# A change to a kernel

A Trainium2 kernel in raw Bass. Each change is traced through the code before it is run; then its result is given, and at the end why.

## The inputs

From the reference program:

~~~python
kernel_name = 'mk_pixart_seq_d2_seqx_r8_760e96'
_drawn_inputs = setup_inputs
~~~

## The kernel

This version passes the check below. Parts that the changes do not touch are left out, as marked.

~~~python
from contextlib import ExitStack
import numpy as np
import concourse.bass as bass
from concourse import mybir
F32 = mybir.dt.float32
F32R = mybir.dt.float32r
BF16 = mybir.dt.bfloat16
U8 = mybir.dt.uint8
ALU = mybir.AluOpType
ACT = mybir.ActivationFunctionType
AX_X = mybir.AxisListType.X
B, S, D = 64, 128, 128
SC = 77
H, HD = 16, 8
G = 4
NG = B // G
NT, NC = G * S, G * SC
F = 4 * D
# ... lines 19 to 24 stand in the diff
NVEC = 25
def for_groups(eng, body):
    body(0, 0)
    with eng.Fori(0, (NG - 2) // 2) as t:
        body(2 * t + 1, 1)
        body(2 * t + 2, 0)
    body(NG - 1, 1)
class Core:
    pass
def is_first(i):
    return isinstance(i, int) and i == 0
def is_last(i):
    return isinstance(i, int) and i == NG - 1
def wait_past(eng, sem, value, i, behind=0):
    if isinstance(value, int) and value <= 0:
        return
    eng.wait_ge(sem, value)
def setup_phase(nc, c, ins, ctx):
    s = lambda n: ctx.enter_context(nc.semaphore(n))
    loads = s("su_loads")
    zeroed, eyed, ready = s("su_zeroed"), s("su_eyed"), s("su_ready")
    psum_full, cond_t, silu_e, silu_d, copied = (s("su_psum_full"), s("su_cond_t"), s("su_silu_e"),
                                                 s("su_silu_d"), s("su_copied"))
    made, masks, mask_ps = s("su_made"), s("su_masks"), s("su_mask_ps")
    steps = s("su_steps")
    n_loads = [0]
    vec = lambda name, n=0: c.vec[:, c.vec_row[name] + n:c.vec_row[name] + n + 1]
    with nc.Block() as block:
        @block.sync
        def _(sp):
            def load(dst, src):
                sp.dma_start(dst, src).then_inc(loads, 16)
                n_loads[0] += 16
# ... lines 58 to 70 stand in the diff
                n = ins[name].shape[0] // 128
                load(c.vec_rows[first:first + n, :], ins[name].rearrange("(c p) -> c p", p=128))
            load(c.cos[:], ins["cos"])
            load(c.sin[:], ins["sin"])
            load(c.mask8[:].bitcast(mybir.dt.int32), ins["mask_SxS_bk0"])
            load(c.key8[0:B, :], ins["mask_BxS2_bf1"])
        @block.gpsimd
        def _(pool):
            nc.gpsimd.memset(c.eye[:], 0.0).then_inc(zeroed, 1)
            nc.gpsimd.memset(c.pick[:], 0.0).then_inc(zeroed, 1)
# ... lines 81 to 91 stand in the diff
            v.memset(c.mean[:], 1.0 / D)
# ... lines 93 to 108 stand in the diff
            v.tensor_scalar(c.key_rows[0:B, :], c.key8[0:B, :], -1.0, BIG, ALU.add, ALU.mult)
            v.tensor_scalar(c.cosq[:], c.cos[:], SCALE, None, ALU.mult)
            v.tensor_scalar(c.sinq[:], c.sin[:], SCALE, None, ALU.mult).then_inc(ready, 1)
            dve.wait_ge(psum_full, 1)
            v.tensor_copy(c.vec[:], c.ps_pj[1][:, 0:NVEC]).then_inc(cond_t, 1)
            v.tensor_copy(c.cond_t[:, 0, :], c.ps_pj[0][:, 0:B]).then_inc(cond_t, 1)
            dve.wait_ge(silu_e, 1)
            v.tensor_scalar(c.cond_t[:, 1, :], c.cond_t[:, 1, :], 1.0, None, ALU.add).then_inc(silu_d, 1)
            dve.wait_ge(silu_d, 1)
            v.reciprocal(c.cond_t[:, 1, :], c.cond_t[:, 1, :]).then_inc(silu_d, 1)
            dve.wait_ge(silu_d, 2)
            v.tensor_tensor(c.cond_t[:, 1, :], c.cond_t[:, 0, :], c.cond_t[:, 1, :], ALU.mult).then_inc(silu_d, 1)
            dve.wait_ge(mask_ps, 1)
            v.tensor_copy(c.mask_t[:], c.ps_mt16[:, 0:S])
            v.tensor_copy(c.key_bias[0:SC, :], c.ps_mt16[0:SC, S:S + B])
            for m in range(13):
                dve.wait_ge(made, m + 1)
                bias = c.vec[:, m:m + 1]
                v.tensor_scalar(c.mod[:, m, :], c.ps_pj[m % 2][:, 0:B], bias, None, ALU.add).then_inc(copied, 1)
            dve.wait_ge(copied, 13)
            for n, m in enumerate((1, 4, 7)):
                v.tensor_scalar(c.mod[:, m, :], c.mod[:, m, :], 1.0, vec("L0_xcond_norm%s_w" % "1c2"[n]), ALU.add, ALU.mult)
            v.tensor_scalar(c.mod[:, 9, :], c.mod[:, 9, :], 1.0, None, ALU.add)
            v.tensor_scalar(c.mod[:, 11, :], c.mod[:, 11, :], 1.0, None, ALU.add)
            dve.wait_ge(made, 14)
            v.tensor_scalar(c.bp[:], c.ps_pj[1][:, 0:1], vec("L1_xcond_bp"), None, ALU.add).then_inc(ready, 1)
        @block.scalar
        def _(act):
            a = nc.scalar
            act.wait_ge(loads, n_loads[0])
            for x in range(2):
                src = c.wqkv[:, D * x:D * x + D].rearrange("p (h t e) -> p h t e", t=2, e=4)
                dst = c.wrot[:, x, :].rearrange("p (h t e) -> p h t e", t=2, e=4)
                for t in range(2):
                    a.activation(dst[:, :, t, :], src[:, :, 1 - t, :], ACT.Copy)
            act.wait_ge(cond_t, 2)
            a.activation(c.cond_t[:, 1, :], c.cond_t[:, 0, :], ACT.Exp, scale=-1.0).then_inc(silu_e, 1)
        @block.tensor
        def _(pe):
            t = nc.tensor
            pe.wait_ge(loads, n_loads[0])
            pe.wait_ge(ready, 1)
            t.transpose(c.ps_pj[1][:, 0:NVEC], c.vec_rows[:], c.eye[0:NVEC, 0:NVEC])
            t.transpose(c.ps_pj[0][:, 0:B], c.cond[:], c.eye[0:B, 0:B]).then_inc(psum_full, 1)
            t.transpose(c.ps_mt16[:, 0:S], c.mask_nat[:], c.eye_bf[:])
            t.transpose(c.ps_mt16[0:SC, S:2 * S], c.key_rows[:], c.eye_bf[:]).then_inc(mask_ps, 1)
            pe.wait_ge(cond_t, 2)
            for m in range(13):
                if m == 9:
                    pe.wait_ge(silu_d, 3)
                if m >= 2:
                    pe.wait_ge(copied, m - 1)
                w = c.ada_w[:, D * m:D * m + D] if m < 9 else c.wss[:, (m - 9) // 2, D * ((m - 9) % 2):D * ((m - 9) % 2) + D]
# ... lines 162 to 168 stand in the diff
    turned_x, turned_c, kept_x, kept_c = s("ld_turned_x"), s("ld_turned_c"), s("ld_kept_x"), s("ld_kept_c")
    with nc.Block() as block:
        @block.sync
        def _(sp):
            def body(i, par):
                if not is_first(i) and not (isinstance(i, int) and i < 2):
                    sp.wait_ge(turned_c, i - 1)
                sp.dma_start(c.in_x[:, par], x[bass.ds(G * i, G)].rearrange("b s d -> s b d")).then_inc(came[par], 16)
                sp.dma_start(c.in_c[0:SC, par], ctx_in[bass.ds(G * i, G)].rearrange("b s d -> s b d")).then_inc(came[par], 16)
            body(0, 0)
            body(1, 1)
            with sp.Fori(1, NG // 2) as t:
                body(2 * t, 0)
                body(2 * t + 1, 1)
        def pairs(eng, body):
            body(0, 0, 0)
            body(1, 1, 0)
            with eng.Fori(1, NG // 2) as t:
                body(2 * t, 0, t)
                body(2 * t + 1, 1, t)
        @block.tensor
        def _(pe):
            def body(i, par, t):
# ... lines 192 to 195 left out
                for b in range(G):
                    m = nc.tensor.transpose(c.ps_st[par][:, S * b:S * b + S], c.in_x[:, par, b, :], c.eye[:])
                m.then_inc(turned_x, 1)
                for b in range(G):
                    m = nc.tensor.transpose(c.ps_nat[par][:, SC * b:SC * b + SC], c.in_c[0:SC, par, b, :], c.eye[0:SC, 0:SC])
# ... lines 201 to 203 left out
        def _(dve):
            def body(i, par, t):
                dve.wait_ge(turned_x, i + 1)
                nc.vector.tensor_copy(c.xt[:, bass.ds(NT * i, NT)], c.ps_st[par][:]).then_inc(kept_x, 1)
            pairs(dve, body)
        @block.scalar
        def _(act):
            def body(i, par, t):
                act.wait_ge(turned_c, i + 1)
                nc.scalar.activation(c.ct[:, bass.ds(NC * i, NC)], c.ps_nat[par][:, 0:NC], ACT.Copy).then_inc(kept_c, 1)
            pairs(act, body)
def norm_phase(nc, c, name, src, dst, n, factor, shift, ctx):
# ... lines 216 to 219 left out
    with nc.Block() as block:
        @block.tensor
        def _(pe):
            def centre(i, par):
                if not (isinstance(i, int) and i < 2):
                    pe.wait_ge(normed, i - 1)
                nc.tensor.matmul(c.ps_st[par][:, 0:w], c.centre[:], src[:, bass.ds(w * i, w)], start=True, stop=True).then_inc(centred, 1)
            def body(i, par):
                if not is_last(i):
# ... lines 229 to 243 left out
                if not (isinstance(i, int) and i < 2):
                    act.wait_ge(inverted, i - 1)
                nc.scalar.activation(c.sd[:, par, 0:w], c.ps_nat[par][:, 0:w], ACT.Sqrt, bias=c.eps[:]).then_inc(rooted, 1)
            for_groups(act, body)
        @block.vector
        def _(dve):
            def body(i, par):
                dve.wait_ge(rooted, i + 1)
                nc.vector.reciprocal(c.rs[:, par, 0:w], c.sd[:, par, 0:w]).then_inc(inverted, 1)
                dve.wait_ge(inverted, i + 1)
                nc.vector.tensor_tensor(c.xn[:, par, 0:w], c.ps_st[par][:, 0:w], c.rs[:, par, 0:w], ALU.mult).then_inc(normed, 1)
                dve.wait_ge(normed, i + 1)
                for b in range(G):
                    nc.vector.tensor_scalar(dst[:, bass.ds(w * i + n * b, n)], c.xn[:, par, n * b:n * b + n],
                                            c.mod[:, factor, bass.ds(G * i + b, 1)], c.mod[:, shift, bass.ds(G * i + b, 1)],
                                            ALU.mult, ALU.add)
            for_groups(dve, body)
def attention_phase(nc, c, name, ctx, *, nk, kv_src, wq, wk, wv, wo, rotate=False, q_bias=None,
                    k_bias=None, pair_mask=False, key_mask=False, gate=None, out_bias=None):
    s = lambda x: ctx.enter_context(nc.semaphore(name + x))
    pj_full = s("_pj_full")
# ... lines 265 to 273 stand in the diff
    st_full, exped, pv_done = s("_st_full"), s("_exped"), s("_pv_done")
    inverted, out_ready = s("_inverted"), s("_out_ready")
    wo_full, added = s("_wo_full"), s("_added")
# ... lines 277 to 283 stand in the diff
    uses = ([("q", wq, 0), ("q", c.wrot[:, 0, :], 1), ("k", wk, 0), ("k", c.wrot[:, 1, :], 1)] if rotate
            else [("q", wq, 0), ("k", wk, 0)])
    with nc.Block() as block:
        @block.tensor
        def _(pe):
            t = nc.tensor
            def bank_free(i, u, par):
                v = u - 2
                if v >= 0:
                    group, use = i, v
                else:
                    group, use = i - 1, v + NP
                if small(group) and group < 0:
                    return
                if use < NV:
                    pe.wait_ge(pj_read_v, NV * group + use + 1)
                else:
                    pe.wait_ge(pj_read_a, group + 1)
            def project(i, par, u):
                bank = c.ps_pj[(par * NP + u) % 2]
                bank_free(i, u, par)
                if u < NV:
                    kind, w, _ = uses[u]
                    src, width = src_of[kind]
                    m = t.matmul(bank[:, 0:width], w, src[:, bass.ds(width * i, width)], start=True, stop=True)
                else:
                    pe.wait_ge(kv_here, i + 1)
                    for b in range(G):
                        m = t.matmul(bank[0:nk, D * b:D * b + D], c.kv_now[:, nk * b:nk * b + nk], wv,
                                     start=b == 0, stop=b == G - 1, skip_group_check=True)
                m.then_inc(pj_full, 1)
# ... lines 315 to 328 stand in the diff
                                 start=False, stop=True, skip_group_check=True)
                if key_mask:
                    m = t.matmul(kept, c.eye_bf[:, bass.ds(G * i + j, 1)].broadcast_to([128, S]),
                                 c.key_rows[:].unsqueeze(1).broadcast_to([128, 4, nk]),
# ... lines 333 to 359 stand in the diff
                step = G * i + j
                pe.wait_ge(exped, 4 * step + hh + 1)
                if hh == 0:
                    pe.wait_ge(pj_read_a, i + 1)
                for g in range(4):
                    out = c.ps_pomt[32 * g:32 * g + 32, :]
                    t.matmul(out[:, 0:S], c.vz[0:nk, par, j, g, 32 * hh:32 * hh + 32], c.p[0:nk, hh, S * g:S * g + S],
                             start=hh == 0, stop=hh == 3, skip_group_check=True)
                for g in range(4):
                    out = c.ps_pomt[32 * g:32 * g + 32, :]
                    m = t.matmul(out[:, S:2 * S], c.ones_z[0:nk, hh, :], c.p[0:nk, hh, S * g:S * g + S],
                                 start=False, stop=hh == 3, skip_group_check=True)
                m.then_inc(pv_done, 1)
            def project_out(i, par):
                pe.wait_ge(out_ready, G * i + G)
                if not (small(i) and i < 1):
                    pe.wait_ge(added, N_ADD * i)
                t.matmul(c.ps_wo[:], wo, c.ot[:, par, :], start=True, stop=True).then_inc(wo_full, 1)
            def body(i, par):
                for j in range(G):
                    if j < G - 1:
                        nxt = lambda hh, j=j: scores(i, par, j + 1, hh)
                    elif is_last(i):
# ... lines 383 to 389 stand in the diff
                    for u in todo:
                        project(i + 1, 1 - par, u)
                    scores_t(i, par, j, 0)
                    nxt(2)
                    scores_t(i, par, j, 1)
                    values(i, par, j, 0)
                    nxt(3)
                    scores_t(i, par, j, 2)
                    values(i, par, j, 1)
                    scores_t(i, par, j, 3)
                    values(i, par, j, 2)
                    if j == 0 and not is_first(i):
                        project_out(i - 1, 1 - par)
                    values(i, par, j, 3)
            for u in range(NP):
                project(0, 0, u)
            for hh in range(4):
                scores(0, 0, 0, hh)
            for_groups(pe, body)
            project_out(NG - 1, 1)
        @block.vector
        def _(dve):
            v = nc.vector
            def take(i, par, u):
                kind, _, half = uses[u]
                width = src_of[kind][1]
                x = 0 if kind == "q" else 1
                bank = c.ps_pj[(par * NP + u) % 2]
# ... lines 418 to 425 stand in the diff
                                    bank[:].rearrange("p (r n) -> p r n", n=64),
                                    table[:].unsqueeze(1).broadcast_to([128, 8, 64]), ALU.mult).then_inc(pj_read_v, 1)
                elif x == 0:
                    v.tensor_scalar(c.whole[:, x, 0:width], bank[:, 0:width], q_bias, SCALE, ALU.add, ALU.mult).then_inc(pj_read_v, 1)
                else:
                    v.tensor_scalar(c.whole[:, x, 0:width], bank[:, 0:width], k_bias, None, ALU.add).then_inc(pj_read_v, 1)
            def maxima(step, j):
# ... lines 433 to 449 stand in the diff
                v.reciprocal(c.rden[:], c.ps_pomt[:, S:2 * S]).then_inc(inverted, 1)
                dve.wait_ge(inverted, step + 1)
                if j == 0 and not (small(i) and i < 2):
                    dve.wait_ge(wo_full, i - 1)
                v.tensor_tensor(c.ot[:, par, S * j:S * j + S], c.ps_pomt[:, 0:S], c.rden[:], ALU.mult).then_inc(out_ready, 1)
            def add_out(i):
                dve.wait_ge(wo_full, i + 1)
                if gate is None:
                    xs = c.xt[:, bass.ds(NT * i, NT)]
                    v.scalar_tensor_tensor(out=xs, in0=c.ps_wo[:], scalar=out_bias, in1=xs, op0=ALU.add, op1=ALU.add).then_inc(added, 1)
                else:
                    for b in range(G):
                        xs = c.xt[:, bass.ds(NT * i + S * b, S)]
                        v.scalar_tensor_tensor(out=xs, in0=c.ps_wo[:, S * b:S * b + S], scalar=c.mod[:, gate, bass.ds(G * i + b, 1)],
# ... lines 464 to 472 stand in the diff
                        add_out(i - 1)
                    normalise(i, par, j)
                    if key_mask and j == 0 and not is_last(i):
                        v.tensor_copy(c.bias_now[0:nk, 1 - par, :], c.key_bias[0:nk, bass.ds(G * (i + 1), G)]).then_inc(biased, 1)
            if key_mask:
# ... lines 478 to 483 stand in the diff
        @block.scalar
        def _(act):
            a = nc.scalar
            def split_high(i, par, x):
# ... lines 488 to 509 stand in the diff
                if not (small(step) and step < 1):
                    act.wait_ge(pv_done, 4 * (step - 1) + hh + 1)
                if key_mask and j == 0 and hh == 0:
                    act.wait_ge(biased, i + 1)
                bias = c.bias_now[0:nk, par, j:j + 1] if key_mask else 0.0
                a.activation(c.p[0:nk, hh, :], c.ps_st[hh % 2][0:nk, :], ACT.Exp, bias=bias).then_inc(exped, 1)
            def body(i, par):
                for j in range(G):
                    keep_max(G * i + j, j)
                    exponentials(i, par, j, 0)
                    exponentials(i, par, j, 1)
                    if not is_last(i):
# ... lines 522 to 534 stand in the diff
        def _(pool):
            def body(i, par):
# ... lines 537 to 569 stand in the diff
        return i // 2
    return (i - par) // 2
def mlp_phase(nc, c, ctx):
    s = lambda x: ctx.enter_context(nc.semaphore("mlp" + x))
    up_full, gelued, down_full, gated, added = s("_up_full"), s("_gelued"), s("_down_full"), s("_gated"), s("_added")
    NF = F // 128
    with nc.Block() as block:
        @block.tensor
        def _(pe):
            banks = [c.ps_nat[0], c.ps_nat[1], c.ps_st[0], c.ps_st[1]]
            def up(i, f):
                if not (isinstance(i, int) and i < 1):
                    pe.wait_ge(gelued, NF * (i - 1) + f + 1)
                nc.tensor.matmul(banks[f][:], c.w1[:, 128 * f:128 * f + 128], c.ht[:, bass.ds(NT * i, NT)], start=True, stop=True).then_inc(up_full, 1)
            def body(i, par):
                if not (isinstance(i, int) and i < 2):
                    pe.wait_ge(gated, G * (i - 1))
                for f in range(NF):
                    if not is_last(i):
                        up(i + 1, f)
                    pe.wait_ge(gelued, NF * i + f + 1)
                    m = nc.tensor.matmul(c.ps_pj[par][:], c.w2[:, f, :], c.hid[par][f], start=f == 0, stop=f == NF - 1)
# ... lines 592 to 596 left out
        def _(act):
            banks = [c.ps_nat[0], c.ps_nat[1], c.ps_st[0], c.ps_st[1]]
            def body(i, par):
                if not (isinstance(i, int) and i < 2):
                    act.wait_ge(down_full, i - 1)
                for f in range(NF):
                    act.wait_ge(up_full, NF * i + f + 1)
                    nc.scalar.activation(c.hid[par][f], banks[f][:], ACT.Gelu_apprx_tanh, bias=c.vec[:, c.vec_row["L0_xcond_mlp_b1"] + f:c.vec_row["L0_xcond_mlp_b1"] + f + 1]).then_inc(gelued, 1)
            for_groups(act, body)
        @block.vector
        def _(dve):
            def body(i, par):
# ... lines 609 to 611 left out
                for b in range(G):
                    nc.vector.tensor_scalar(c.xn[:, par, S * b:S * b + S], c.ps_pj[par][:, S * b:S * b + S], c.vec[:, c.vec_row["L0_xcond_mlp_b2"]:c.vec_row["L0_xcond_mlp_b2"] + 1],
# ... lines 614 to 616 left out
        def _(pool):
            def body(i, par):
                pool.wait_ge(gated, G * (i + 1))
                xs = c.xt[:, bass.ds(NT * i, NT)]
                nc.gpsimd.tensor_tensor(xs, xs, c.xn[:, par, :], ALU.add).then_inc(added, 1)
            for_groups(pool, body)
def store_phase(nc, c, out, ctx):
    s = lambda x: ctx.enter_context(nc.semaphore("out" + x))
    fetched, turned, copied = s("_fetched"), s("_turned"), s("_copied")
    stored = [s("_stored0"), s("_stored1")]
    with nc.Block() as block:
        @block.scalar
        def _(act):
            def body(i, par):
                if not (isinstance(i, int) and i < 2):
                    act.wait_ge(turned, i - 1)
                nc.scalar.activation(c.ot[:, par, :], c.xt[:, bass.ds(NT * i, NT)], ACT.Copy).then_inc(fetched, 1)
            for_groups(act, body)
        @block.tensor
        def _(pe):
            def body(i, par):
                pe.wait_ge(fetched, i + 1)
                if not (isinstance(i, int) and i < 2):
                    pe.wait_ge(copied, i - 1)
                for b in range(G):
                    m = nc.tensor.transpose(c.ps_st[par][:, S * b:S * b + S], c.ot[:, par, S * b:S * b + S], c.eye[:])
# ... lines 643 to 645 left out
        def _(dve):
            def body(i, par):
                dve.wait_ge(turned, i + 1)
                if not (isinstance(i, int) and i < 2):
                    dve.wait_ge(stored[par], 16 * pair_no(i, par))
                nc.vector.tensor_copy(c.in_x[:, par].rearrange("p b d -> p (b d)"), c.ps_st[par][:]).then_inc(copied, 1)
            for_groups(dve, body)
        @block.sync
        def _(sp):
            def body(i, par):
                sp.wait_ge(copied, i + 1)
                sp.dma_start(out[bass.ds(G * i, G)].rearrange("b s d -> s b d"), c.in_x[:, par]).then_inc(stored[par], 16)
            for_groups(sp, body)
            sp.wait_ge(stored[0], 16 * NG // 2)
            sp.wait_ge(stored[1], 16 * NG // 2)
def two_layers(nc, ins, out):
    with ExitStack() as ctx:
        c = Core()
        def sb(name, shape, dt=F32):
            return ctx.enter_context(nc.sbuf_tensor(name, shape, dt))
        c.xt = sb("xt", [D, B * S])
        c.ht = sb("ht", [D, B * S])
        c.ct = sb("ct", [D, B * SC])
        c.wqkv = sb("wqkv", [D, 3 * D])
        c.wrot = sb("wrot", [D, 2, D])
        c.w0 = sb("w0", [D, 5, D])
        c.w1 = sb("w1", [D, F])
        c.w2 = sb("w2", [128, F // 128, D])
        c.wq = sb("wq", [D, D])
        c.wkv = sb("wkv", [D, 2 * D])
        c.wp = sb("wp", [D, D])
        c.vec = sb("vec", [128, NVEC])
        c.bp = sb("bp", [128, 1])
        c.cos = sb("cos", [128, 64])
        c.sin = sb("sin", [128, 64])
        c.cosq = sb("cosq", [128, 64])
        c.sinq = sb("sinq", [128, 64])
        c.mask8 = sb("mask8", [S, S], U8)
        c.key8 = sb("key8", [128, SC], U8)
        c.mask_nat = sb("mask_nat", [S, S], BF16)
        c.mask_t = sb("mask_t", [S, S], BF16)
        c.key_bias = sb("key_bias", [128, B])
        c.bias_now = sb("bias_now", [128, 2, G])
# ... lines 689 to 697 stand in the diff
        c.ones_z = sb("ones_z", [128, 4, 32])
# ... lines 699 to 714 stand in the diff
                 [c.whole[:, 0], c.whole[:, 1], c.p[:, 2], c.p[:, 3]]]
        c.sq, c.sd, c.rs, c.xn = c.part[:, 0], c.part[:, 1], c.whole[:], c.p[:, 0:2]
        c.in_x = c.p[:, 0:2].rearrange("p a (b d) -> p a b d", d=D)
# ... lines 718 to 723 stand in the diff
        ps = lambda name, dt=F32: ctx.enter_context(nc.psum_tensor(name, [128, 512], dt))
        c.vec_row = VEC_ROW
        c.ps_nat = [ps("ps_nat0"), ps("ps_nat1")]
        c.ps_st = [ps("ps_st0"), ps("ps_st1")]
        c.ps_pj = [ps("ps_pj0"), ps("ps_pj1")]
        c.ps_pomt = ps("ps_pomt")
        c.ps_wo = ps("ps_wo")
        c.ps_mt16 = c.ps_wo[:].bitcast(BF16)
        setup_phase(nc, c, ins, ctx)
        load_phase(nc, c, ins["x"], ins["ctx_1024"], ctx)
        norm_phase(nc, c, "n1", c.xt, c.ht, S, 1, 0, ctx)
        attention_phase(nc, c, "sa", ctx, nk=S, kv_src=c.ht, wq=c.wqkv[:, 0:D], wk=c.wqkv[:, D:2 * D], wv=c.wqkv[:, 2 * D:3 * D],
                        wo=c.w0[:, 0, :], rotate=True, pair_mask=True, gate=2)
        norm_phase(nc, c, "n2", c.xt, c.ht, S, 4, 3, ctx)
        attention_phase(nc, c, "ca", ctx, nk=SC, kv_src=c.ct, wq=c.w0[:, 1, :], wk=c.w0[:, 2, :], wv=c.w0[:, 3, :], wo=c.w0[:, 4, :],
                        q_bias=0.0, k_bias=0.0, key_mask=True, gate=5)
        norm_phase(nc, c, "n3", c.xt, c.ht, S, 7, 6, ctx)
        mlp_phase(nc, c, ctx)
        norm_phase(nc, c, "n4", c.xt, c.ht, S, 9, 10, ctx)
        norm_phase(nc, c, "n5", c.ct, c.ct, SC, 11, 12, ctx)
        attention_phase(nc, c, "xa", ctx, nk=SC, kv_src=c.ct, wq=c.wq[:], wk=c.wkv[:, 0:D], wv=c.wkv[:, D:2 * D], wo=c.wp[:],
                        q_bias=c.vec[:, VEC_ROW["L1_xcond_bq"]:VEC_ROW["L1_xcond_bq"] + 1],
                        k_bias=c.vec[:, VEC_ROW["L1_xcond_bkv"]:VEC_ROW["L1_xcond_bkv"] + 1], out_bias=c.bp[:, 0:1])
        store_phase(nc, c, out, ctx)
def rope_tables():
    n = 64
    inv = 1.0 / 10000.0 ** (np.arange(0, HD, 2, dtype=np.float32) / HD)
# ... lines 751 to 753 left out
    sin[:, :HD // 2] *= -1
    return np.ascontiguousarray(np.tile(cos.T, (H, 1))), np.ascontiguousarray(np.tile(sin.T, (H, 1)))
_INS = ["x", "cond_1024", "ctx_1024", "mask_BxS2_bf1", "mask_SxS_bk0"] + ["L0_xcond_" + n for n in (
    "adaLN_W", "adaLN_b", "norm1_w", "qkv_W", "attn_out_W", "normc_w", "cq_W", "ck_W", "cv_W", "co_W", "norm2_w",
    "mlp_W1", "mlp_b1", "mlp_W2", "mlp_b2")] + ["L1_xcond_" + n for n in (
        "Wq", "bq", "Wkv", "bkv", "Wp", "bp", "Wss_q", "bss_q", "Wss_kv", "bss_kv")]
def kernel(**inputs):
# ... lines 761 to 775 left out
    out = nc.dram_tensor("out_0_dram", (B, S, D), F32, kind="ExternalOutput").ap()
# ... lines 777 to 779 left out
~~~

## The check

Each version is built for the chip and then run in the instruction-level simulator with its race detector on. The run must end, and the outputs must be finite and agree with the reference within bounds. A version can fail by a data race, a semaphore race, a deadlock, NaN or inf, wrong values, a read of memory that it has not written, or a refusal by the build. The simulator fills memory that was never written with NaN and refuses most reads of bytes that still belong to an earlier tile.

## Change 1, to the kernel above

~~~diff
--- before.py
+++ after.py
@@ -19,6 +19,10 @@
 EPS = 1e-5
 SCALE = 1.0 / float(np.sqrt(HD))
 BIG = 2.0 ** 126
+HIGH = ((0, 1, 2), (0, 3, 5))
+MID = ((3, 4), (1, 4))
+LOW = (5, 2)
+SLOTS = 8
 VEC_ROW = {"L0_xcond_adaLN_b": 0, "L1_xcond_bss_q": 9, "L1_xcond_bss_kv": 11, "L0_xcond_norm1_w": 13,
            "L0_xcond_normc_w": 14, "L0_xcond_norm2_w": 15, "L0_xcond_mlp_b2": 16, "L1_xcond_bq": 17, "L1_xcond_bp": 18,
            "L0_xcond_mlp_b1": 19, "L1_xcond_bkv": 23}
@@ -58,13 +62,18 @@
             load(c.cond[:], ins["cond_1024"])
             load(c.ada_w[:], ins["L0_xcond_adaLN_W"])
             load(c.wqkv[:], ins["L0_xcond_qkv_W"])
-            for n, name in enumerate(("attn_out_W", "cq_W", "ck_W", "cv_W", "co_W")):
-                load(c.w0[:, n, :], ins["L0_xcond_" + name])
+            for n, name in enumerate(("cq_W", "ck_W", "cv_W")):
+                load(c.w0[:, n + 1, :], ins["L0_xcond_" + name])
             load(c.w1[:], ins["L0_xcond_mlp_W1"])
             load(c.w2[:], ins["L0_xcond_mlp_W2"].rearrange("(f p) n -> p f n", p=128))
             load(c.wq[:], ins["L1_xcond_Wq"])
             load(c.wkv[:], ins["L1_xcond_Wkv"])
-            load(c.wp[:], ins["L1_xcond_Wp"])
+            load(c.wp_in[:], ins["L1_xcond_Wp"])
+            for dst, name in ((c.w0[:, 0, :], "L0_xcond_attn_out_W"), (c.w0[:, 4, :], "L0_xcond_co_W"), (c.wp[:], "L1_xcond_Wp")):
+                rows = ins[name].rearrange("(cc g e) n -> cc g e n", cc=2, g=4)
+                for g in range(4):
+                    for cc in range(2):
+                        load(dst[32 * g + 16 * cc:32 * g + 16 * cc + 16, :], rows[cc, g])
             load(c.wss[:, 0, :], ins["L1_xcond_Wss_q"])
             load(c.wss[:, 1, :], ins["L1_xcond_Wss_kv"])
             for name, first in c.vec_row.items():
@@ -81,11 +90,11 @@
             pool.wait_ge(zeroed, 2)
             nc.gpsimd.affine_select(out=c.eye[:], in_=c.eye[:], compare_op=ALU.not_equal, fill=1.0,
                                     base=0, pattern=[[-1, 128]], channel_multiplier=1).then_inc(eyed, 1)
-            for a in range(8):
+            for n, a in enumerate((0, 1, 2, 4, 5, 6)):
                 nc.gpsimd.affine_select(out=c.pick[:], in_=c.pick[:], compare_op=ALU.not_equal,
                                         fill=1.0, base=-16 * a, pattern=[[-1, 16]],
                                         channel_multiplier=1).then_inc(eyed, 1)
-                pool.wait_ge(eyed, a + 2)
+                pool.wait_ge(eyed, n + 2)
         @block.vector
         def _(dve):
             v = nc.vector
@@ -93,16 +102,15 @@
             v.memset(c.key_rows[:], 0.0)
             v.memset(c.eps[:], EPS)
             v.memset(c.vz[:], 0.0)
-            v.memset(c.hl_q[:, 3, :].bitcast(F32), 0.0)
-            v.memset(c.hl_k[:, 3, :].bitcast(F32), 0.0)
+            v.memset(c.parts[:], 0.0)
+            v.memset(c.nm[:], 0.0)
             v.memset(c.ones_z[:], 0.0).then_inc(steps, 1)
             dve.wait_ge(steps, 1)
             for hh in range(4):
                 v.memset(c.ones_z[:, hh, HD * hh:HD * hh + HD], 1.0)
-            dve.wait_ge(eyed, 9)
+            dve.wait_ge(eyed, 7)
             v.tensor_scalar(c.centre[:], c.eye[:], -1.0 / D, None, ALU.add)
             v.tensor_copy(c.eye_bf[:], c.eye[:])
-            v.tensor_copy(c.eye_r[:], c.eye[:])
             v.tensor_copy(c.head_sel[:], c.pick[:].unsqueeze(2).broadcast_to([128, H, S]))
             dve.wait_ge(loads, n_loads[0])
             v.tensor_scalar(c.mask_nat[:], c.mask8[:], -1.0, BIG, ALU.add, ALU.mult).then_inc(masks, 1)
@@ -162,7 +170,7 @@
                 t.matmul(c.ps_pj[m % 2][:, 0:B], w, c.cond_t[:, 0 if m < 9 else 1, :],
                          start=True, stop=True).then_inc(made, 1)
             pe.wait_ge(copied, 12)
-            t.matmul(c.ps_pj[1][:, 0:1], c.wp[:], vec("L1_xcond_bkv", 1), start=True, stop=True).then_inc(made, 1)
+            t.matmul(c.ps_pj[1][:, 0:1], c.wp_in[:], vec("L1_xcond_bkv", 1), start=True, stop=True).then_inc(made, 1)
 def load_phase(nc, c, x, ctx_in, ctx):
     s = lambda n: ctx.enter_context(nc.semaphore(n))
     came = [s("ld_came0"), s("ld_came1")]
@@ -265,9 +273,11 @@
     pj_read_v = s("_pj_read_v")
     pj_read_a = s("_pj_read_a")
     turned = s("_turned")
+    high, mid = s("_high"), s("_mid")
+    rest, low = s("_rest"), s("_low")
+    doubled = s("_doubled")
     biased = s("_biased")
     kv_here = s("_kv_here")
-    high, low = s("_high"), s("_low")
     stacked = [s("_stacked0"), s("_stacked1")]
     nat_full, maxed = s("_nat_full"), s("_maxed")
     max_split, max_turned, max_kept = s("_max_split"), s("_max_turned"), s("_max_kept")
@@ -277,7 +287,10 @@
     NV = 4 if rotate else 2
     NP = NV + 1
     wk_cols = G * nk
-    pitch = nk + nk % 2
+    pitch = nk
+    half = lambda hh: slice(64 * (hh % 2), 64 * (hh % 2) + 64)
+    pair = lambda hh, g: 4 * (hh // 2) + g
+    head = lambda hh, g: 2 * pair(hh, g) + hh % 2
     N_ADD = G if gate is not None else 1
     small = lambda i: isinstance(i, int)
     src_of = {"q": (c.ht, NT), "k": (kv_src, wk_cols), "v": (kv_src, wk_cols)}
@@ -315,14 +328,14 @@
             def scores(i, par, j, hh):
                 step = G * i + j
                 if j == 0 and hh == 0:
-                    pe.wait_ge(stacked[par], 128 * ((i - par) // 2 + 1) if small(i) else 128 * (pair_no(i, par) + 1))
+                    pe.wait_ge(stacked[par], 256 * (pair_no(i, par) + 1))
                 if not (small(step) and 4 * step + hh < 2):
                     pe.wait_ge(maxed, 4 * step + hh - 1)
                 bank = c.ps_nat[hh % 2]
                 kept = bank[:, 0:4 * pitch].rearrange("p (g k) -> p g k", g=4)[:, :, 0:nk]
                 for g in range(4):
-                    m = t.matmul(bank[:, pitch * g:pitch * g + pitch], c.qst[32 * hh:32 * hh + 32, par, g, S * j:S * j + S],
-                                 c.kst[32 * hh:32 * hh + 32, par, g, nk * j:nk * j + pitch],
+                    m = t.matmul(bank[:, pitch * g:pitch * g + pitch], c.qst[half(hh), par, pair(hh, g), S * j:S * j + S],
+                                 c.kst[half(hh), par, pair(hh, g), nk * j:nk * j + pitch],
                                  start=g == 0, stop=g == 3, skip_group_check=True)
                 if pair_mask:
                     m = t.matmul(kept, c.eye_bf[:], c.mask_nat[:].unsqueeze(1).broadcast_to([128, 4, nk]),
@@ -333,27 +346,27 @@
                                  start=False, stop=True, skip_group_check=True)
                 m.then_inc(nat_full, 1)
             def turn_max(step):
-                pe.wait_ge(max_split, 2 * step + 2)
+                pe.wait_ge(max_split, 4 * step + 4)
                 if not (small(step) and step < 1):
                     pe.wait_ge(max_kept, step)
                     pe.wait_ge(out_ready, step)
-                t.transpose(c.ps_pomt[:, 256:384].bitcast(F32R), c.nm[:], c.eye_r[:]).then_inc(max_turned, 1)
+                t.transpose(c.ps_pomt[:, 256:320].bitcast(BF16), c.nm[:], c.eye_bf[:]).then_inc(max_turned, 1)
             def scores_t(i, par, j, hh):
                 step = G * i + j
                 if not (small(step) and 4 * step + hh < 2):
                     pe.wait_ge(exped, 4 * step + hh - 1)
                 bank = c.ps_st[hh % 2]
-                rows = slice(32 * hh, 32 * hh + 32)
+                rows = half(hh)
                 for g in range(4):
-                    t.matmul(bank[0:nk, S * g:S * g + S], c.kst[rows, par, g, nk * j:nk * j + nk],
-                             c.qst[rows, par, g, S * j:S * j + S], start=g == 0, stop=False, skip_group_check=True)
+                    t.matmul(bank[0:nk, S * g:S * g + S], c.kst[rows, par, pair(hh, g), nk * j:nk * j + nk],
+                             c.qst[rows, par, pair(hh, g), S * j:S * j + S], start=g == 0, stop=False, skip_group_check=True)
                 if pair_mask:
                     t.matmul(bank[0:nk, :], c.eye_bf[:], c.mask_t[:].unsqueeze(1).broadcast_to([128, 4, S]),
                              start=False, stop=False, skip_group_check=True)
                 if hh == 0:
                     pe.wait_ge(max_kept, step + 1)
                 for g in range(4):
-                    m = t.matmul(bank[0:nk, S * g:S * g + S], c.head_sel[rows, 4 * hh + g, 0:nk], c.mt[rows, j % 2, :],
+                    m = t.matmul(bank[0:nk, S * g:S * g + S], c.head_sel[rows, head(hh, g), 0:nk], c.mt[rows, j % 2, :],
                                  start=False, stop=g == 3, skip_group_check=True)
                 m.then_inc(st_full, 1)
             def values(i, par, j, hh):
@@ -383,7 +396,7 @@
                         nxt = lambda hh: None
                     else:
                         nxt = lambda hh: scores(i + 1, 1 - par, 0, hh)
-                    todo = [] if is_last(i) else {0: range(0, NV // 2), 1: range(NV // 2, NV), 2: range(NV, NP), 3: ()}[j]
+                    todo = [] if is_last(i) else {0: range(0, NV), 1: range(NV, NP), 2: (), 3: ()}[j]
                     nxt(0)
                     nxt(1)
                     turn_max(G * i + j)
@@ -418,8 +431,6 @@
                 dve.wait_ge(pj_full, NP * i + u + 1)
                 if not (small(i) and i < 1):
                     dve.wait_ge(turned if rotate else low, 2 * (i - 1) + x + 1)
-                    if not rotate:
-                        dve.wait_ge(high, 2 * (i - 1) + x + 1)
                 if rotate:
                     table = ((c.cosq, c.sinq), (c.cos, c.sin))[x][half]
                     v.tensor_tensor(c.part[:, x, half, :].rearrange("p (r n) -> p r n", n=64),
@@ -433,17 +444,27 @@
                 for hh in range(4):
                     dve.wait_ge(nat_full, 4 * step + hh + 1)
                     if hh == 0 and not (small(step) and step < 1):
-                        dve.wait_ge(max_split, 2 * step)
+                        dve.wait_ge(max_split, 4 * step)
                     v.tensor_reduce(c.negmax[:, 4 * hh:4 * hh + 4], c.ps_nat[hh % 2][:, 0:4 * pitch].rearrange("p (g k) -> p g k", g=4)[:, :, 0:nk],
                                     AX_X, ALU.max, negate=True).then_inc(maxed, 1)
                 dve.wait_ge(maxed, 4 * step + 4)
                 if not (small(step) and step < 1):
                     dve.wait_ge(max_turned, step)
-                nm = c.nm[:].rearrange("p (r t h) -> p r t h", r=4, t=2)
-                neg = c.negmax[:].unsqueeze(1).broadcast_to([128, 4, H])
-                v.tensor_copy(nm[:, :, 0, :], neg).then_inc(max_split, 1)
-                dve.wait_ge(max_split, 2 * step + 1)
-                v.tensor_tensor(nm[:, :, 1, :], neg, nm[:, :, 0, :].bitcast(F32), ALU.subtract).then_inc(max_split, 1)
+                nm = c.nm[:].rearrange("p (r t h) -> p r t h", r=2, t=4)
+                twice = lambda ap: ap.unsqueeze(1).broadcast_to([128, 2, H])
+                v.tensor_copy(nm[:, :, 0, :], twice(c.negmax[:])).then_inc(max_split, 1)
+                dve.wait_ge(max_split, 4 * step + 1)
+                v.tensor_tensor(c.negrest[:], c.negmax[:], nm[:, 0, 0, :], ALU.subtract).then_inc(max_split, 1)
+                dve.wait_ge(max_split, 4 * step + 2)
+                v.tensor_copy(nm[:, :, 1, :], twice(c.negrest[:])).then_inc(max_split, 1)
+                dve.wait_ge(max_split, 4 * step + 3)
+                v.tensor_tensor(nm[:, :, 2, :], twice(c.negrest[:]), nm[:, :, 1, :], ALU.subtract).then_inc(max_split, 1)
+            def double(i, x, which):
+                width = NT if x == 0 else wk_cols
+                slots = (HIGH if which == 0 else MID)[x]
+                dve.wait_ge(high if which == 0 else mid, 2 * i + x + 1)
+                for to in slots[1:]:
+                    v.tensor_copy(c.parts[:, x, to, 0:width], c.parts[:, x, slots[0], 0:width]).then_inc(doubled, 1)
             def normalise(i, par, j):
                 step = G * i + j
                 dve.wait_ge(pv_done, 4 * step + 4)
@@ -464,9 +485,12 @@
                                                in1=xs, op0=ALU.mult, op1=ALU.add).then_inc(added, 1)
             def body(i, par):
                 for j in range(G):
-                    todo = [] if is_last(i) else {0: range(0, NV // 2), 1: range(NV // 2, NV), 2: (), 3: ()}[j]
-                    for u in todo:
-                        take(i + 1, 1 - par, u)
+                    if j == 0 and not is_last(i):
+                        for u in range(NV):
+                            take(i + 1, 1 - par, u)
+                    if j in (1, 2) and not is_last(i):
+                        double(i + 1, 0, j - 1)
+                        double(i + 1, 1, j - 1)
                     if not (is_last(i) and j == G - 1):
                         maxima(G * i + j + 1, j + 1)
                     if j == 0 and not is_first(i):
@@ -478,6 +502,9 @@
                 v.tensor_copy(c.bias_now[0:nk, 0, :], c.key_bias[0:nk, 0:G]).then_inc(biased, 1)
             for u in range(NV):
                 take(0, 0, u)
+            for which in range(2):
+                for x in range(2):
+                    double(0, x, which)
             maxima(0, 0)
             for_groups(dve, body)
             add_out(NG - 1)
@@ -488,22 +515,26 @@
                 width = NT if x == 0 else wk_cols
                 act.wait_ge(turned if rotate else pj_read_v, 2 * i + x + 1)
                 if not (small(i) and i < 1):
-                    act.wait_ge(stacked[1 - par], 128 * pair_no(i - 1, 1 - par) + 64 * x + 64)
-                out = c.hl_q[:, 0:2, :] if x == 0 else c.hl_k[:, 0:4:2, 0:width]
-                a.activation(out, c.whole[:, x, 0:width].unsqueeze(1).broadcast_to([128, 2, width]), ACT.Copy).then_inc(high, 1)
+                    act.wait_ge(stacked[1 - par], 256 * pair_no(i - 1, 1 - par) + 128 * x + 128)
+                a.activation(c.parts[:, x, HIGH[x][0], 0:width], c.whole[:, x, 0:width], ACT.Copy).then_inc(high, 1)
+            def split_mid(i, x):
+                width = NT if x == 0 else wk_cols
+                act.wait_ge(rest, 2 * i + x + 1)
+                a.activation(c.parts[:, x, MID[x][0], 0:width], c.whole[:, x, 0:width], ACT.Copy).then_inc(mid, 1)
             def take_values(i, par):
                 act.wait_ge(pj_full, NP * i + NP)
                 if not (small(i) and i < 2):
                     act.wait_ge(pv_done, 16 * (i - 1))
-                for b in range(G):
-                    m = a.activation(c.vz[0:nk, par, b].rearrange("p g (hh e) -> p g hh e", e=40)[:, :, :, 0:HD],
-                                     c.ps_pj[(par * NP + NV) % 2][0:nk, D * b:D * b + D].rearrange("p (g hh d) -> p g hh d", g=4, hh=4), ACT.Copy)
+                for hh in range(4):
+                    src = c.ps_pj[(par * NP + NV) % 2][0:nk, :].rearrange("p (b t f) -> p b t f", b=G, t=H // 2)
+                    m = a.activation(c.vz[0:nk, par, :, :, 40 * hh:40 * hh + HD],
+                                     src[:, :, pair(hh, 0):pair(hh, 0) + 4, HD * (hh % 2):HD * (hh % 2) + HD], ACT.Copy)
                 m.then_inc(pj_read_a, 1)
             def keep_max(step, j):
                 act.wait_ge(max_turned, step + 1)
                 if not (small(step) and step < 2):
                     act.wait_ge(st_full, 4 * (step - 1))
-                a.activation(c.mt[:, j % 2, :], c.ps_pomt[:, 256:384], ACT.Copy).then_inc(max_kept, 1)
+                a.activation(c.mt[:, j % 2, :], c.ps_pomt[:, 256:320].bitcast(BF16), ACT.Copy).then_inc(max_kept, 1)
             def exponentials(i, par, j, hh):
                 step = G * i + j
                 act.wait_ge(st_full, 4 * step + hh + 1)
@@ -522,13 +553,18 @@
                         if j == 0:
                             split_high(i + 1, 1 - par, 0)
                         if j == 1:
-                            split_high(i + 1, 1 - par, 1)
+                            split_mid(i + 1, 0)
+                            split_mid(i + 1, 1)
                         if j == 2:
                             take_values(i + 1, 1 - par)
                     exponentials(i, par, j, 2)
                     exponentials(i, par, j, 3)
+                    if j == 0 and not is_last(i):
+                        split_high(i + 1, 1 - par, 1)
             split_high(0, 0, 0)
             split_high(0, 0, 1)
+            split_mid(0, 0)
+            split_mid(0, 1)
             take_values(0, 0)
             for_groups(act, body)
         @block.gpsimd
@@ -537,33 +573,38 @@
                 if not (small(i) and i < 1):
                     pool.wait_ge(pj_full, NP * i)
                 nc.gpsimd.tensor_copy(c.kv_now[:, 0:wk_cols], kv_src[:, bass.ds(wk_cols * i, wk_cols)]).then_inc(kv_here, 1)
-                for x in range(2):
-                    width = NT if x == 0 else wk_cols
-                    if rotate:
+                if rotate:
+                    for x in range(2):
                         pool.wait_ge(pj_read_v, NV * i + 2 * x + 2)
                         if not (small(i) and i < 1):
-                            pool.wait_ge(high, 2 * (i - 1) + x + 1)
                             pool.wait_ge(low, 2 * (i - 1) + x + 1)
                         nc.gpsimd.tensor_tensor(c.whole[:, x, :], c.part[:, x, 0, :], c.part[:, x, 1, :], ALU.add).then_inc(turned, 1)
+                for x in range(2):
+                    w = slice(0, NT if x == 0 else wk_cols)
                     pool.wait_ge(high, 2 * i + x + 1)
-                    hl = c.hl_q if x == 0 else c.hl_k
-                    nc.gpsimd.tensor_tensor(hl[:, 2 - x, 0:width], c.whole[:, x, 0:width], hl[:, 0, 0:width].bitcast(F32), ALU.subtract).then_inc(low, 1)
+                    nc.gpsimd.tensor_tensor(c.whole[:, x, w], c.whole[:, x, w], c.parts[:, x, HIGH[x][0], w], ALU.subtract).then_inc(rest, 1)
+                for x in range(2):
+                    w = slice(0, NT if x == 0 else wk_cols)
+                    pool.wait_ge(mid, 2 * i + x + 1)
+                    nc.gpsimd.tensor_tensor(c.parts[:, x, LOW[x], w], c.whole[:, x, w], c.parts[:, x, MID[x][0], w], ALU.subtract).then_inc(low, 1)
             for_groups(pool, body)
         @block.sync
         def _(sp):
             def body(i, par):
                 number = (lambda v: v) if small(i) else sp.snap
                 split = [number(2 * i + 1), number(2 * i + 2)]
+                copied = number(6 * i + 6)
                 used = number(16 * (i - 1))
                 for x in range(2):
                     width = NT if x == 0 else wk_cols
-                    hl, st = (c.hl_q, c.qst) if x == 0 else (c.hl_k, c.kst)
-                    if x == 0 and not (small(i) and i < 2):
-                        sp.wait_ge(st_full, used)
+                    st = c.qst if x == 0 else c.kst
+                    if x == 0:
+                        if not (small(i) and i < 2):
+                            sp.wait_ge(st_full, used)
+                        sp.wait_ge(doubled, copied)
                     sp.wait_ge(low, split[x])
-                    sp.wait_ge(high, split[x])
-                    for g in range(4):
-                        sp.dma_start(st[:, par, g, 0:width].bitcast(F32), hl[32 * g:32 * g + 32, :, 0:width].bitcast(F32)).then_inc(stacked[par], 16)
+                    for t in range(H // 2):
+                        sp.dma_start(st[:, par, t, 0:width], c.parts[16 * t:16 * t + 16, x, :, 0:width]).then_inc(stacked[par], 16)
             for_groups(sp, body)
 def pair_no(i, par):
     if isinstance(i, int):
@@ -689,9 +730,8 @@
         c.key_rows = sb("key_rows", [128, SC], BF16)
         c.eye = sb("eye", [128, 128])
         c.eye_bf = sb("eye_bf", [128, 128], BF16)
-        c.eye_r = sb("eye_r", [128, 128], F32R)
         c.pick = sb("pick", [128, H])
-        c.head_sel = sb("head_sel", [128, H, S], F32R)
+        c.head_sel = sb("head_sel", [128, H, S], BF16)
         c.mean = sb("mean", [D, D])
         c.centre = sb("centre", [D, D])
         c.eps = sb("eps", [128, 1])
@@ -699,16 +739,16 @@
         c.mod = sb("mod", [D, 13, B])
         c.part = sb("part", [D, 2, 2, NT])
         c.whole = sb("whole", [D, 2, NT])
-        c.hl_q = sb("hl_q", [D, 4, NT], F32R)
-        c.hl_k = sb("hl_k", [D, 4, NT], F32R)
-        c.qst = sb("qst", [128, 2, 4, NT], F32R)
-        c.kst = sb("kst", [128, 2, 4, NT], F32R)
+        c.parts = sb("parts", [D, 2, SLOTS, NT], BF16)
+        c.qst = sb("qst", [128, 2, H // 2, NT], BF16)
+        c.kst = sb("kst", [128, 2, H // 2, NT], BF16)
         c.vz = sb("vz", [128, 2, G, 4, 160])
         c.p = sb("p", [128, 4, NT])
         c.kv_now = sb("kv_now", [D, NT])
         c.negmax = sb("negmax", [S, H])
-        c.nm = sb("nm", [S, 128], F32R)
-        c.mt = sb("mt", [128, 2, S], F32R)
+        c.nm = sb("nm", [S, 128], BF16)
+        c.negrest = sb("negrest", [S, H])
+        c.mt = sb("mt", [128, 2, S], BF16)
         c.rden = sb("rden", [D, S])
         c.ot = sb("ot", [D, 2, NT])
         c.hid = [[c.part[:, 0, 0], c.part[:, 0, 1], c.part[:, 1, 0], c.part[:, 1, 1]],
@@ -718,6 +758,7 @@
         c.in_c = c.p[:, 2:4].rearrange("p a (b d) -> p a b d", d=D)
         c.ada_w = c.ht[:, 0:9 * D]
         c.wss = c.ht[:, 9 * D:13 * D].rearrange("p (a n) -> p a n", a=2)
+        c.wp_in = c.ht[:, 16 * D:17 * D]
         c.cond = c.ht[0:B, 17 * D:18 * D]
         c.cond_t = c.ht[:, 18 * D:19 * D].rearrange("p (a b) -> p a b", a=2)
         c.vec_rows = c.ht[0:NVEC, 19 * D:20 * D]
~~~

### Trace

1. The hunks, in order.
- Constants: HIGH, MID, LOW and SLOTS.
- Setup loads: `w0[:,0]`, `w0[:,4]` and `wp` in permuted 16-row pieces, and `wp_in`.
- Pool: `pick` with six bands, `eyed` ending at 7.
- Vector setup: memsets of `parts` and `nm`; `eye_r` dropped.
- `made` matmul: reads `wp_in`.
- Attention semaphores: `mid`, `rest`, `doubled` added; `pitch`, `half`, `pair`, `head`.
- PE: scores, turn_max, scores_t and the projection schedule.
- Vector: take, maxima, double and the body.
- Scalar: split_high, split_mid, take_values, keep_max.
- Pool: rest and low. Sync: eight DMAs per x, `stacked` counted by 256.
- Buffers: bf16 `parts`, `qst`, `kst`, `nm`, `mt`, `head_sel`; new `negrest`; `wp_in` in `ht`.

2. Space. `hl_q` and `hl_k` took 2·4·512·4 = 16384 B; `parts` takes 2·8·512·2 = 16384 B. `qst` stays at 2·8·512·2 = 16384 B. `head_sel` halves and `eye_r` goes. The total shrinks.

3. Weights. `values` puts (hh,g) at row 32g+8hh+d. Scores take `pair(hh,g)` and `half(hh)`, so the true feature is 64(hh//2)+16g+8(hh%2)+d. The load puts feature 64cc+16g+e at `dst[32 * g + 16 * cc ...]`; with hh=2cc+h2 and e=8h2+d both rows agree. take_values reads `pair(hh, 0):pair(hh, 0) + 4` of eight 16-wide blocks, at `HD * (hh % 2)`, which is the same feature. `wp_in` keeps natural order for the `bkv` column, and columns 16D to 17D of `ht` overlap none of the printed aliases (0 to 13D, then 17D onward). Closed.

4. Parts. The DMA source [16, 8, width] fills 128 rows as d·8+slot, so features 0-7 of a pair give rows 0-63. Slot products are h·h, h·m, h·l, m·h, m·m, l·h, then 0·0 from `v.memset(c.parts[:], 0.0)`. Those are the wanted terms of a three-way bf16 split, and the zero slots are written before use. Closed.

5. Counts. `double` increments 2 per x for HIGH and 1 per x for MID, 6 per group; Sync waits `6 * i + 6`. Per x, 8·16 = 128 on `stacked`, 256 per group; scores wait 256·(pair_no+1). First trip 256, group 2 waits 512, group 15 (par 1, pair 7) waits 2048. `max_split` rises 4 per step, and turn_max waits 4·step+4. `eyed` is 1+6 = 7. All agree.

6. Can `parts` be overwritten while a DMA reads it? split_high waits `256 * pair_no(i - 1, 1 - par) + 128 * x + 128`. The x=1 DMAs share that semaphore, so could they meet the x=0 wait? The Trainium skill's DMA page warns that in-flight DMAs sharing one semaphore can do that. At group 1, x=0 waits 128 while 256 are coming. The old code had the same shape with 64 and 128, so the exposure exists in principle and is not newly shaped by this diff. It remains a possible race on an early x=0 slot.

7. The split chain. ACT `high` waits for the old DMA. Pool's rest waits `high`, ACT's mid waits `rest`, Pool's low waits `mid`, and Vector's copies wait `high` or `mid`. In-place `whole` is read by mid before low, and the next write of `whole` waits `low`. Every read-after-write has a wait, including the same-Pool one, which passes through ACT. Closed.

8. Deadlock, body i. Vector at j=0 takes all NV uses first. PE at j=0 does nxt(0), nxt(1), turn_max, then projects 0..NV-1 before nxt(2), and nxt(0) and nxt(1) wait only on maxima of the step already finished. For rotate, u=1 needs use 4 of group i, freed by ACT at j=2 of the previous body. Vector at j=1 waits for `high` of x=1, which ACT gives after exponentials 3 of j=0; PE supplies these after Vector's maxima at j=0. Mid follows on ACT at j=1, and Vector wants it at j=2. The PE wants `stacked` only at j=3. In the prologue `double(0, ...)` needs only ACT and Pool. At the last group `is_last` drops all of it. No cycle.

9. The max split. `negrest` is read by two later Vector instructions, and its next write follows the `4 * step` wait. `nm[:, :, 1, :]` is read after 4·step+3. The t=3 columns are zero from setup. The bf16 transpose writes 128 unit-step elements into 64 fp32 words, aligned pairs as the skill's PSUM page requires, with a bf16 identity. ACT reads it back as bf16, which that page allows. Closed.

10. Which max does a head receive? The producer is unchanged: `c.negmax[:, 4 * hh:4 * hh + 4]`, so (hh,g) sits at column 4hh+g. `nm` is filled with that h order: column 64r+16t+h. After transposition, row 64r+16t+h of `mt` holds column h. `pick` has ones where p = 16a+h, a in 0,1,2,4,5,6, so `head_sel[rows, h]` sums the three parts of column h. The consumer now asks for `c.head_sel[rows, head(hh, g), 0:nk]`, with head = 8(hh//2)+2g+hh%2.

11. By hand. hh=0: g=0 asks 0 and its own is 0; g=1 asks 2, own 1; g=2 asks 4, which belongs to (1,0); g=3 asks 6, which belongs to (1,2). hh=1: g=0 asks 1, own 4. hh=3: g=3 asks 15, own 15. Only a few heads get their own maximum. Does `pick` or `nm` undo it? `twice(c.negmax[:])` copies straight, and `affine_select` with `pattern=[[-1, 16]]` gives the identity order. Nothing undoes it.

12. Effect. A shift constant over the keys cancels in softmax, so a foreign max is harmless while the heads' maxima differ by less than about 88. Pair-masked keys are shared by all heads of a query, so masking adds no mismatch. If scores are large, exp overflows to inf, or every term underflows and `v.reciprocal(c.rden[:], ...)` takes 1/0 and 0·inf gives NaN. `_drawn_inputs` is not printed in detail, so the scale is not known. The kernel computes every score once just for the maximum and carries q, k and the maximum in three parts, which points to large scores where neither a missing max nor low precision would do.

13. Forecast. The wrong column in step 10 is certain on every schedule; its harm depends on score magnitude. The shared semaphore in step 6 is only possible and keeps its old shape. The likely first failure is inf or NaN out of `exponentials` or `rden`; mild scores would let it pass.

Verdict before the run: it produces NaN or inf (chance of passing: 30 in 100).

### Result

The version produced NaN or inf.

~~~text
NonfiniteError: dt.float32@ps_st0_set:[[512, 128], [1, 512]]_acted has 48 nonfinite elements, 0.0732421875%
~~~

## Trying a fix

Steps 10 to 12 found it. The message counts 48 nonfinite elements, 48/65536 = 0.0732421875%, in an access named for `ps_st0`, where `exponentials` reads even `hh`. Scores and `negmax` columns share `4 * hh + g`; `head` must name that order, so mending it alone suffices.

~~~diff
--- before.py
+++ after.py
@@ -291,5 +291,5 @@
     half = lambda hh: slice(64 * (hh % 2), 64 * (hh % 2) + 64)
     pair = lambda hh, g: 4 * (hh // 2) + g
-    head = lambda hh, g: 2 * pair(hh, g) + hh % 2
+    head = lambda hh, g: 4 * hh + g
     N_ADD = G if gate is not None else 1
     small = lambda i: isinstance(i, int)
~~~

Each head now subtracts the maximum reduced from its own scores, so every exponent is near or below zero and the denominator stays positive. No count, wait or buffer moves. Step 6's exposure also closes: before ACT splits group i+1 it has passed `keep_max` of group i, which follows the PE's wait for all 256 on `stacked`. The remaining risk is a hidden precision or left-out-line fault. Chance of passing: 90 in 100.

The patched version passed the check.

The run confirms that naming the storage order in `head` is enough to pass; the patched version was not run on a chip. It cures the fault and gives up no overlap and no part of the change. Storing `negmax` columns in true head order would serve as well, untried. "Step 6's exposure also closes" names no effect of the patch: the order of waits, which the patch leaves alone, already closed it.

## Why change 1 failed

A selector of a stored value must use the index order in which the value was stored. That order comes from the write in `maxima`, which the change leaves alone. Before the change `scores_t` selected with the same order, and that protected these lines. The change re-paired heads and selected by true head number instead, which agrees with the stored column for four of sixteen heads. The code settles that a chip would apply the same wrong shift, so the fault is real there too.

The trace in hindsight. The forecast was right, and by the real cause: steps 10 and 11 decide the case and hold.

Step 12 rested on a guess: the input scale is not printed, and large scores were inferred from the kernel's care with maxima and precision. The message fits the overflow path, though it does not say whether the values are inf or NaN; the other path named there, underflow and 1/0, is not shown by the run.

Step 6 is wrong to leave "a possible race". Before ACT reaches `split_high` for group i+1, it has passed `keep_max` of group i. That waits for `turn_max`, which the PE issues after waiting for all of group i's 256 increments on `stacked`. Both x's DMAs have then landed, so the wait for 128 cannot be filled early in a way that matters. This rests on the order of the waits, before and after the patch, and the patched version's pass agrees with it.

To carry over. When a change re-pairs heads, follow the index of each per-head value from the line that stores it to the line that selects it: here a storage column and a true head number were both 0 to 15 but ordered differently.
